# Upper bound of the per-expert cut-off search: double-buffered thresholds and a running minimum of failed thresholds

A Trainium2 kernel in raw Bass, reviewed for correctness before it was run.

## The reference

~~~python
import numpy as np
import jax
import jax.numpy as jnp
def _softmax(x, axis=-1):
    return jax.nn.softmax(x, axis=axis)
def _gelu(x):
    return jax.nn.gelu(x, approximate=True)
def _silu(x):
    return jax.nn.silu(x)
def _sigmoid(x):
    return jax.nn.sigmoid(x)
def _layernorm(x, axis=-1, eps=1e-05):
    m = jnp.mean(x, axis=axis, keepdims=True)
    v = jnp.var(x, axis=axis, keepdims=True)
    return (x - m) / jnp.sqrt(v + eps)
def _scatter_add(tgt, idx, src, axis=0):
    return tgt.at[idx].add(src)
def _segment_sum(src, seg, n):
    return jax.ops.segment_sum(src, seg, n)
kernel_name = 'mk_audio_tower_d1_tok_audfeat512_r4_913191'
def setup_inputs(seed: int=0):
    np.random.seed(seed)
    _w = jnp.asarray
    def _rec_inputs():
        import jax
        import jax.numpy as jnp
        _rk = jax.random.key(seed)
        x = -0.000520686 + 1.00062 * jax.random.normal(jax.random.fold_in(_rk, 1), (16, 32, 750), jnp.float32)
        return x
    x = _rec_inputs()
    def _L0_tok_setup():
        import jax, jax.numpy as jnp
        import numpy as np
        ALPHA = 0.1
        def ewma(y, alpha=ALPHA):
            y_t = jnp.swapaxes(y, 0, 1)
            def step(carry, xt):
                c = alpha * xt + (1.0 - alpha) * carry
                return (c, c)
            _, out = jax.lax.scan(step, y_t[0], y_t[1:])
            out = jnp.concatenate([y_t[:1], out], axis=0)
            return jnp.swapaxes(out, 0, 1)
        key = jax.random.key(seed)
        k1, k2, k3, k4, k5 = jax.random.split(key, 5)
        B, C, T, D = (32, 32, 512, 128)
        x = jax.random.normal(k1, (B, C, T), dtype=jnp.float32)
        W_ve = jax.random.normal(k2, (D, C), dtype=jnp.float32) * (1.0 / np.sqrt(C))
        b_ve = jax.random.normal(k3, (D,), dtype=jnp.float32) * 0.01
        W_lin = jax.random.normal(k4, (D, D), dtype=jnp.float32) * (1.0 / np.sqrt(D))
        b_lin = jax.random.normal(k5, (D,), dtype=jnp.float32) * 0.01
        return {'x': x, 'W_ve': W_ve, 'b_ve': b_ve, 'W_lin': W_lin, 'b_lin': b_lin}
    _L0_tok_all = _L0_tok_setup()
    _L0_tok_in = {k: v for k, v in _L0_tok_all.items() if k in ('W_ve', 'b_ve', 'W_lin', 'b_lin')}
    del _L0_tok_all
    def _L0_attn_setup():
        import jax, jax.numpy as jnp
        import numpy as np
        import math
        HEADS = 8
        key = jax.random.key(seed)
        ks = jax.random.split(key, 9)
        B, T, E = (2, 512, 128)
        s = 1.0 / math.sqrt(E)
        return {'x': jax.random.normal(ks[0], (B, T, E), jnp.float32), 'wq': jax.random.normal(ks[1], (E, E), jnp.float32) * s, 'bq': jax.random.normal(ks[2], (E,), jnp.float32) * s, 'wk': jax.random.normal(ks[3], (E, E), jnp.float32) * s, 'bk': jax.random.normal(ks[4], (E,), jnp.float32) * s, 'wv': jax.random.normal(ks[5], (E, E), jnp.float32) * s, 'bv': jax.random.normal(ks[6], (E,), jnp.float32) * s, 'wg': jax.random.normal(ks[7], (E, E), jnp.float32) * s, 'bg': jax.random.normal(ks[8], (E,), jnp.float32) * s}
    _L0_attn_all = _L0_attn_setup()
    _L0_attn_in = {k: v for k, v in _L0_attn_all.items() if k in ('wq', 'bq', 'wk', 'bk', 'wv', 'bv', 'wg', 'bg')}
    del _L0_attn_all
    def _L0_ffn_setup():
        import jax, jax.numpy as jnp
        import numpy as np
        B, T, D = (4, 2048, 128)
        E, F, CAP = (8, 512, 1024)
        key = jax.random.key(seed)
        ks = jax.random.split(key, 6)
        s = 0.02
        return {'x': jax.random.normal(ks[0], (B, T, D), dtype=jnp.float32), 'Wr': jax.random.normal(ks[1], (D, E), dtype=jnp.float32) * s, 'W1': jax.random.normal(ks[2], (E, D, F), dtype=jnp.float32) * s, 'b1': jax.random.normal(ks[3], (E, F), dtype=jnp.float32) * s, 'W2': jax.random.normal(ks[4], (E, F, D), dtype=jnp.float32) * s, 'b2': jax.random.normal(ks[5], (E, D), dtype=jnp.float32) * s}
    _L0_ffn_all = _L0_ffn_setup()
    _L0_ffn_in = {k: v for k, v in _L0_ffn_all.items() if k in ('Wr', 'W1', 'b1', 'W2', 'b2')}
    del _L0_ffn_all
    return {'x': x, 'L0_tok_W_ve': _L0_tok_in['W_ve'], 'L0_tok_b_ve': _L0_tok_in['b_ve'], 'L0_tok_W_lin': _L0_tok_in['W_lin'], 'L0_tok_b_lin': _L0_tok_in['b_lin'], 'L0_attn_wq': _L0_attn_in['wq'], 'L0_attn_bq': _L0_attn_in['bq'], 'L0_attn_wk': _L0_attn_in['wk'], 'L0_attn_bk': _L0_attn_in['bk'], 'L0_attn_wv': _L0_attn_in['wv'], 'L0_attn_bv': _L0_attn_in['bv'], 'L0_attn_wg': _L0_attn_in['wg'], 'L0_attn_bg': _L0_attn_in['bg'], 'L0_ffn_Wr': _L0_ffn_in['Wr'], 'L0_ffn_W1': _L0_ffn_in['W1'], 'L0_ffn_b1': _L0_ffn_in['b1'], 'L0_ffn_W2': _L0_ffn_in['W2'], 'L0_ffn_b2': _L0_ffn_in['b2']}
def reference(x, L0_tok_W_ve, L0_tok_b_ve, L0_tok_W_lin, L0_tok_b_lin, L0_attn_wq, L0_attn_bq, L0_attn_wk, L0_attn_bk, L0_attn_wv, L0_attn_bv, L0_attn_wg, L0_attn_bg, L0_ffn_Wr, L0_ffn_W1, L0_ffn_b1, L0_ffn_W2, L0_ffn_b2):
    import jax
    import jax.numpy as jnp
    def _L0_tok_ref(x, W_ve, b_ve, W_lin, b_lin):
        import jax, jax.numpy as jnp
        import numpy as np
        ALPHA = 0.1
        def ewma(y, alpha=ALPHA):
            y_t = jnp.swapaxes(y, 0, 1)
            def step(carry, xt):
                c = alpha * xt + (1.0 - alpha) * carry
                return (c, c)
            _, out = jax.lax.scan(step, y_t[0], y_t[1:])
            out = jnp.concatenate([y_t[:1], out], axis=0)
            return jnp.swapaxes(out, 0, 1)
        xt = jnp.transpose(x, (0, 2, 1))
        B, T, C = xt.shape
        x_diff = jnp.concatenate([jnp.zeros((B, 1, C), dtype=xt.dtype), xt[:, 1:, :] - xt[:, :-1, :]], axis=1)
        x_emb = jnp.einsum('btc,dc->btd', x_diff, W_ve) + b_ve
        x_lr = ewma(x_emb)
        x_rl = jnp.flip(ewma(jnp.flip(x_emb, axis=1)), axis=1)
        x_smooth = (x_lr + x_rl) * 0.5
        return jnp.einsum('btd,ed->bte', x_smooth, W_lin) + b_lin
    def _L0_attn_ref(x, wq, bq, wk, bk, wv, bv, wg, bg):
        import jax, jax.numpy as jnp
        import numpy as np
        import math
        HEADS = 8
        B, T, E = x.shape
        H = HEADS
        D = E // H
        gammas = 1.0 - 2.0 ** (-5.0 - jnp.arange(H, dtype=jnp.float32))
        q = (x @ wq.T + bq).reshape(B, T, H, D)
        k = (x @ wk.T + bk).reshape(B, T, H, D)
        v = (x @ wv.T + bv).reshape(B, T, H, D)
        idx = jnp.arange(T)
        rel = idx[None, :] - idx[:, None]
        decay = jnp.where(rel[None] >= 0, gammas[:, None, None] ** rel[None].astype(jnp.float32), 0.0)
        scores = jnp.einsum('bihd,bjhd->bhij', q, k) / math.sqrt(D)
        scores = scores * decay[None]
        out = jnp.einsum('bhij,bjhd->bihd', scores, v).reshape(B, T, E)
        gate = jax.nn.silu(x @ wg.T + bg)
        return gate * out
    def _L0_ffn_ref(x, Wr, W1, b1, W2, b2):
        import jax, jax.numpy as jnp
        import numpy as np
        B, T, D = (4, 2048, 128)
        E, F, CAP = (8, 512, 1024)
        Bb, Tt, Dd = x.shape
        N = Bb * Tt
        C = min(CAP, N)
        x_flat = x.reshape(N, Dd)
        logits = x_flat @ Wr
        probs = jax.nn.softmax(logits, axis=0)
        vals, idx = jax.lax.top_k(probs.T, C)
        selected = x_flat[idx]
        h = jax.nn.gelu(jnp.einsum('ecd,edf->ecf', selected, W1) + b1[:, None, :], approximate=False)
        out_e = jnp.einsum('ecf,efd->ecd', h, W2) + b2[:, None, :]
        weighted = vals[..., None] * out_e
        output = jnp.zeros_like(x_flat).at[idx.reshape(-1)].add(weighted.reshape(-1, Dd))
        return output.reshape(Bb, Tt, Dd)
    h = _L0_tok_ref(x, L0_tok_W_ve, L0_tok_b_ve, L0_tok_W_lin, L0_tok_b_lin)
    h = h + _L0_attn_ref(_layernorm(h, axis=-1), L0_attn_wq, L0_attn_bq, L0_attn_wk, L0_attn_bk, L0_attn_wv, L0_attn_bv, L0_attn_wg, L0_attn_bg)
    h = h + _L0_ffn_ref(_layernorm(h, axis=-1), L0_ffn_Wr, L0_ffn_W1, L0_ffn_b1, L0_ffn_W2, L0_ffn_b2)
    return h
_drawn_inputs = setup_inputs
def setup_inputs(seed=0):
    import zlib
    import numpy as np
    out = dict(_drawn_inputs(seed))
    spreads = {}
    factors = {'L0_ffn_Wr': 64.0,
     'L0_ffn_W1': 64.0,
     'L0_ffn_b1': 200.0,
     'L0_ffn_W2': 64.0,
     'L0_ffn_b2': 200.0}
    for name, (base, spread) in spreads.items():
        noise = np.random.default_rng([zlib.crc32(name.encode()), seed]).standard_normal(out[name].shape)
        drawn = base * np.exp(spread * noise) if base else spread * noise
        out[name] = jnp.asarray(drawn.astype(out[name].dtype))
    for name, factor in factors.items():
        out[name] = (out[name] * factor).astype(out[name].dtype)
    return out
~~~

## The kernel before

This version passed the check below.

Parts that the change does not touch are left out, as marked.

~~~python
from contextlib import ExitStack
import numpy as np
import concourse.bass as bass
from concourse import mybir
F32 = mybir.dt.float32
BF16 = mybir.dt.bfloat16
I32 = mybir.dt.int32
U32 = mybir.dt.uint32
ALU = mybir.AluOpType
ACT = mybir.ActivationFunctionType
AX_X = mybir.AxisListType.X
B, CH, T, D = 16, 32, 750, 128
H, DH = 8, 16
C = 125
NC = T // C
HALF = NC // 2
N = B * T
E, F, CAP = 8, 512, 1024
FT = F // 128
G = CAP // 128
TILES = N // C
RUN = 4
RUNS = TILES // RUN
ROW = D + E
ALPHA = 0.1
EPS = 1e-5
ROUNDS = 16
DVE_PART = 500
HOT_PARTS = 3
UNROLL = 4
class Item:
    def __init__(self, no, pair, slot):
        self.no, self.pair, self.slot = no, pair, slot
def item(no):
    return Item(no, no // 2, no % 2)
UNITS = ["x0", "x1", "o0", "o1", "q0", "a5", "q1", "k0", "k1", "a4", "g0", "g1", "h0", "a3",
         "t0", "t1", "v0", "v1", "a2", "h1", "b0", "b1", "lg", "a1", "s0", "s1", "lt", "a0"]
BANKS = 4
OF_ITEM = {"o": -1, "b": -1, "l": -1, "a": 0, "h": 2}
def bank_of(unit):
    return UNITS.index(unit) % BANKS
def before_in_bank(step, unit):
    at = UNITS.index(unit)
    while True:
        at -= BANKS
        if at < 0:
            at, step = at + len(UNITS), step - 1
        if isinstance(step, int) and step < -2:
            return None, None
        former = UNITS[at]
        no = step + OF_ITEM.get(former[0], 1)
        if not isinstance(no, int) or 0 <= no < B:
            return former, no
def early(it, n):
    return it is not None and isinstance(it.no, int) and it.no < n
CONSTS = {}
FIRST = 256
def constants():
    p = np.arange(128)
    head = p // DH
    gamma = 1.0 - 2.0 ** (-5.0 - head.astype(np.float64))
    i = np.arange(C)
    parts = {
# ... lines 64 to 73 left out
        "expert_of": (p[:, None] % E == np.arange(E)[None, :]),
        "k_of": np.broadcast_to(np.arange(1, 4)[None, :], (128, 3)),
        "same_twice": 2.0 * (p[:, None] % E == p[None, :] % E),
        "sign_base": np.broadcast_to(np.array([0, T - DVE_PART, T])[None, :], (128, 3)),
        "partition": p[:, None],
        "even_odd": np.concatenate([np.broadcast_to(head % 2 == k, (128, 128)) for k in range(2)], axis=1),
# ... lines 80 to 87 left out
    for name, a in parts.items():
        CONSTS[name] = (at, a.shape[1])
        at += a.shape[1]
        cols.append(a.astype(np.float32))
    return np.ascontiguousarray(np.concatenate(cols, axis=1))
def program(nc, x, w_ve, b_ve, w_lin, b_lin, wq, bq, wk, bk, wv, bv, wg, bg, wr, w1, b1, w2, b2,
            consts, out):
    constants()
    smooth_dram = nc.dram_tensor("smooth_dram", (B, CH, T), F32).ap()
    rows_dram = nc.dram_tensor("rows_dram", (N, ROW), F32).ap()
# ... lines 98 to 102 left out
    with ExitStack() as ctx:
        def sb(name, shape, dt=F32):
            return ctx.enter_context(nc.sbuf_tensor(name, shape, dt))
        def psum(name, shape, dt=F32):
            return ctx.enter_context(nc.psum_tensor(name, shape, dt))
        def sem(name):
            return ctx.enter_context(nc.semaphore(name))
        cst = sb("cst", [128, consts.shape[1]])
        numbers16 = sb("numbers16", [128, (128 + G) * RUN + TILES], BF16)
        def const(name, rows=128):
            at, n = CONSTS[name]
            return cst[0:rows, at:at + n]
        ident = const("ident")
        logits = sb("logits", [C, NC, B * E])
        w_col = sb("w_col", [128, 3])
# ... lines 118 to 129 left out
        def s1(name, shape, dt=F32):
            return stage1.enter_context(nc.sbuf_tensor(name, shape, dt))
# ... lines 132 to 161 left out
        def p1(name, shape):
            return stage1.enter_context(nc.psum_tensor(name, shape, F32))
# ... lines 164 to 200 left out
        def chunk(c):
            return slice(c * C, (c + 1) * C)
        def items_of_loop(i, odd):
            if odd:
                return (i * 2 + 1, Item(i * 2, i, 0), Item(i * 2 + 1, i, 1), Item(i * 2 + 2, i + 1, 0),
                        Item(i * 2 + 3, i + 1, 1))
            return (i * 2, Item(i * 2 - 1, i - 1, 1), Item(i * 2, i, 0), Item(i * 2 + 1, i, 1),
                    Item(i * 2 + 2, i + 1, 0))
        def all_steps(eng, step):
# ... lines 210 to 264 left out
        def _(pe):
# ... lines 266 to 269 left out
            pe.matmul(bank[2][CH:CH + 1, D:2 * D], bve_in[:, :], lin_T[:, :], start=True, stop=False,
                      skip_group_check=True)
            pe.matmul(bank[2][CH:CH + 1, D:2 * D], const("ones")[0:1, 0:1], blin_in[:, :], start=False, stop=True,
                      skip_group_check=True).then_inc(setup_pe, 1)
            pe.wait_ge(consts_in, 16 * 10)
# ... lines 275 to 442 left out
        def _(act):
# ... lines 444 to 453 left out
            def step(n, before, own, after, coming):
# ... lines 455 to 480 left out
                if after:
                    if not early(after, 2):
                        act.wait_ge(read["a0"], after.no - 1)
                    for k in range(2):
                        act.wait_ge(filled[f"g{k}"], after.no + 1)
                        act.activation(gate[after.slot][:, k * HALF * C:(k + 1) * HALF * C],
                                       bank[bank_of(f"g{k}")][:, 0:HALF * C], ACT.Silu,
                                       bias=w_col[:, 2:3]).then_inc(read[f"g{k}"], 1)
                if coming:
                    if not early(coming, 2):
# ... lines 491 to 518 left out
        def _(pool):
# ... lines 520 to 522 left out
            def step(n, before, own, after, coming):
                def high_mask(c):
                    if not after:
                        return
                    done = own.no * NC + (NC - 1 - c)
                    pool.wait_ge(high_copied, done + 1)
                    p = prob[c % 2][:, H // 2:H, :]
                    pool.tensor_tensor(p, p, const("keep", C).unsqueeze(1).broadcast_to([C, H // 2, C]),
                                       ALU.mult).then_inc(high_masked, 1)
                def inverse_root(moments_ready, done, m, r):
                    pool.wait_ge(moments_ready, done)
                    return pool.tensor_tensor(r[:, :], m[:, :, 1], const("half", C), ALU.pow)
                def split_values(k):
                    if k == 0:
# ... lines 537 to 540 left out
                    pool.tensor_tensor(v_split[after.slot][:, cs, :, :],
                                       v_tok[after.slot][:, cs, :].unsqueeze(2).broadcast_to([C, HALF, 2, D]),
                                       const("even_odd", C).rearrange("p (w d) -> p w d", w=2).unsqueeze(1)
                                       .broadcast_to([C, HALF, 2, D]), ALU.mult).then_inc(v_split_done, 1)
                if own:
# ... lines 546 to 552 left out
                if after:
                    pool.wait_ge(read["q0"], after.no + 1)
                    pool.wait_ge(read["q1"], after.no + 1)
                    pool.tensor_tensor(q_odd[after.slot][:, :], q_dec[after.slot][:, :],
                                       const("odd_head").broadcast_to([D, T]), ALU.mult).then_inc(q_odd_done, 1)
                if own:
                    high_mask(1)
# ... lines 560 to 569 left out
        def _(dve):
# ... lines 571 to 573 left out
            def smooth_part(j):
# ... lines 575 to 580 left out
                dve.wait_ge(scan_step, 5 * j + 3)
                dve.tensor_tensor_scan(fwd[:, :], keep9[:, :], scaled[:, :], 0.0, ALU.mult, ALU.add).then_inc(scan_step, 1)
                dve.wait_ge(scan_step, 5 * j + 4)
                dve.tensor_scalar(scaled[:, T - 1:T], diff[:, T - 1:T], 0.5, None, ALU.mult).then_inc(scan_step, 1)
                dve.wait_ge(scan_step, 5 * j + 5)
                dve.tensor_tensor_scan(bwd[:, ::-1], keep9[:, :], scaled[:, ::-1], 0.0, ALU.mult,
                                       ALU.add).then_inc(scan_step, 1)
                dve.wait_ge(scan_step, 5 * j + 6)
                dve.tensor_tensor(smooth[:, j, :], fwd[:, :], bwd[:, :], ALU.add).then_inc(smooth_done, 1)
            smooth_part(0)
            smooth_part(1)
            def step(n, before, own, after, coming):
                def low_scores(c):
                    dve.wait_ge(low_scored, own.no * NC + (NC - c))
                    prob_free(dve, own, c)
                    keep = const("keep", C).unsqueeze(1).unsqueeze(1).broadcast_to([C, 2, 2, C])
                    dve.tensor_tensor(prob[c % 2][:, 0:H // 2, :].rearrange("p (g e) i -> p g e i", e=2),
                                      ps_score[0:C, 0:2, 0:2 * C].rearrange("p g (e i) -> p g e i", e=2),
# ... lines 599 to 604 left out
                def state_products(k):
                    lo, hi = ((1, NC - 1), (0, 1))[k]
                    dve.wait_ge(filled[f"s{k}"], after.no + 1)
                    dve.tensor_tensor(state[after.slot][:, lo:hi, :],
                                      bank[bank_of(f"s{k}")][:, 0:(hi - lo) * D].rearrange("p (c d) -> p c d", d=D),
                                      const("block_decay").unsqueeze(1).broadcast_to([D, hi - lo, D]),
                                      ALU.mult).then_inc(read[f"s{k}"], 1)
                def states():
                    st = state[own.slot]
                    dve.wait_ge(read["s1"], own.no + 1)
                    for k, c in enumerate(range(NC - 3, -1, -1)):
                        if k:
                            dve.wait_ge(state_step, own.no * (NC - 3) + k)
                        i = dve.scalar_tensor_tensor(st[:, c, :], st[:, c + 1, :], const("chunk_decay"), st[:, c, :],
                                                     ALU.mult, ALU.add)
                        i.then_inc(state_done if c == 0 else state_step, 1)
                def gated_out(c):
# ... lines 622 to 628 left out
                def residual():
# ... lines 630 to 632 left out
                    for k in range(2):
                        cs = slice(k * HALF, (k + 1) * HALF)
                        dve.wait_ge(filled[f"o{k}"], before.no + 1)
                        dve.tensor_tensor(h2_sb[before.slot][:, cs, :],
                                          bank[bank_of(f"o{k}")][0:C, 0:HALF * D].rearrange("p (c d) -> p c d", d=D),
                                          h_kept[:, cs, :], ALU.add).then_inc(read[f"o{k}"], 1)
                def norm_stats(src, st, st_done, mo, mo_step, no):
                    for c in range(NC):
# ... lines 641 to 647 left out
                    dve.wait_ge(mo_step, 2 * no + 1)
                    dve.tensor_scalar(mo[:, :, 1], mo[:, :, 1], EPS, None, ALU.add).then_inc(mo_step, 1)
                def normalise(dst, src, mo, r, r_done, done, no):
                    dve.wait_ge(r_done, no + 1)
# ... lines 652 to 654 left out
                    i.then_inc(done, 1)
                def projected(unit, k, dst, bias, decay):
                    b = bank_of(unit)
                    dve.wait_ge(filled[unit], after.no + 1)
                    cols = slice(k * HALF * C, (k + 1) * HALF * C)
                    dve.scalar_tensor_tensor(
                        dst[:, cols].rearrange("p (c i) -> p c i", i=C),
                        bank[b][:, 0:HALF * C].rearrange("p (c i) -> p c i", i=C), bias,
                        decay.unsqueeze(1).broadcast_to([128, HALF, C]), ALU.add, ALU.mult).then_inc(read[unit], 1)
                if own:
                    low_scores(5)
# ... lines 666 to 668 left out
                if after:
                    if not early(after, 2):
                        dve.wait_ge(filled["a0"], after.no - 1)
                    projected("q0", 0, q_dec[after.slot], w_col[:, 0:1], const("q_decay"))
                if own:
                    low_scores(4)
                    gated_out(5)
                if after:
                    projected("q1", 1, q_dec[after.slot], w_col[:, 0:1], const("q_decay"))
                    for k in range(2):
                        projected(f"k{k}", k, k_dec[after.slot], w_col[:, 1:2], const("k_decay"))
                if own:
                    low_scores(3)
# ... lines 682 to 695 left out
                if after:
                    for k in range(2):
                        dve.wait_ge(filled[f"v{k}"], after.no + 1)
                        dve.tensor_tensor(v_tok[after.slot][:, k * HALF:(k + 1) * HALF, :],
                                          bank[bank_of(f"v{k}")][0:C, 0:HALF * D].rearrange("p (c d) -> p c d", d=D),
                                          v_bias[:, :].unsqueeze(1).broadcast_to([C, HALF, D]), ALU.add
                                          ).then_inc(read[f"v{k}"], 1)
                if own:
# ... lines 704 to 717 left out
                    normalise(xn, h_sb[coming.slot], moments, rstd, rstd_done, xn_done, coming.no)
                    if early(coming, 1):
                        smooth_part(2)
                if before:
                    dve.wait_ge(filled["lt"], before.no + 1)
                    lg = bank[bank_of("lt")][0:C, 0:NC * 32].rearrange("p (c e) -> p c e", e=32)[:, :, 0:E]
                    dve.tensor_copy(row_sb[before.slot][:, :, D:ROW], lg).then_inc(logits_done, 1)
                    dve.tensor_copy(logits[:, :, bass.ds(before.no * E, E)], lg).then_inc(read["lt"], 1)
                if own:
                    gated_out(0)
            all_steps(dve, step)
        stage1.close()
        def s2(name, shape, dt=F32):
            return ctx.enter_context(nc.sbuf_tensor(name, shape, dt))
        lg_rows = s2("lg_rows", [128, T])
        scratch = s2("scratch", [128, T])
        scratch_part = s2("scratch_part", [128, DVE_PART])
        scratch_act = s2("scratch_act", [128, T])
        scratch_act_part = s2("scratch_act_part", [128, T - DVE_PART])
        row_ends = s2("row_ends", [128, 2])
        ends = s2("ends", [1, 2, E])
        ends_all = s2("ends_all", [128, 2, E])
        ends_sel = s2("ends_sel", [128, 2, E])
        top_low = s2("top_low", [128, 2])
        neg_top = s2("neg_top", [128, 1 + E])
        exp_sum = s2("exp_sum", [128, 1])
        exp_sums = s2("exp_sums", [128, E])
        inv_sum = s2("inv_sum", [128, E])
        low = s2("low", [128, 1])
        width = [s2(f"width{k}", [128, 1]) for k in range(2)]
        thresholds = s2("thresholds", [128, 3])
        counts = s2("counts", [128, 2])
        sign_sums = s2("sign_sums", [128, 2])
        passed = s2("passed", [128, 3])
        n_passed = s2("n_passed", [128, 1])
        high = s2("high", [128, 1])
        sure = s2("sure", [128, T])
        band = s2("band", [128, T])
        offsets = s2("offsets", [128, 2])
        sure_rank = s2("sure_rank", [128, T])
        band_rank = s2("band_rank", [128, T])
        place = s2("place", [128, T])
        place_tok = s2("place_tok", [C, E, TILES], I32)
        block_int = s2("block_int", [C, E, TILES], I32)
        slot_int = s2("slot_int", [C, E, TILES], I32)
        block16 = s2("block16", [C, E, TILES], BF16)
        slot16 = s2("slot16", [C, E, TILES], BF16)
        slot_hot = [s2(f"slot_hot{k}", [C, RUNS, 128, RUN], BF16) for k in range(2)]
        block_hot = s2("block_hot", [C, RUNS, G, RUN], BF16)
        block_val = [s2(f"block_val{k}", [C, RUNS, 2 * G, RUN], BF16) for k in range(2)]
        carrier = s2("carrier", [1, 1])
        idx_tile = s2("idx_tile", [128, G])
        idx = [s2(f"idx{k}", [128, G], U32) for k in range(2)]
        idx_add = [s2(f"idx_add{k}", [128, G], U32) for k in range(2)]
        taken = [s2(f"taken{k}", [128, G, ROW]) for k in range(2)]
        takenT = s2("takenT", [D, CAP])
        hidden = s2("hidden", [128, FT, CAP])
        weight_exp = s2("weight_exp", [128, G])
        weight = s2("weight", [128, G])
        y_sum = s2("y_sum", [128, G, D])
        y = [s2(f"y{k}", [128, G, D]) for k in range(2)]
        w1_sb = [s2(f"w1_sb{k}", [D, F]) for k in range(2)]
        w2_sb = [s2(f"w2_sb{k}", [128, FT, D]) for k in range(2)]
        b1_sb = [s2(f"b1_sb{k}", [128, FT]) for k in range(2)]
        b2_sb = [s2(f"b2_sb{k}", [128, D]) for k in range(2)]
        banks = [psum(f"bank2_{k}", [128, 512]) for k in range(8)]
        ps_idx, ps_T, ps_H, ps_Y = banks[0], banks[1:3], banks[3:6], banks[6:8]
        turned = sem("turned")
        lg_copied = sem("lg_copied")
        dve_step = sem("dve_step")
        ends_turned = sem("ends_turned")
        ends_done = sem("ends_done")
# ... lines 790 to 794 left out
        inverse_done = sem("inverse_done")
        thresholds_set = sem("thresholds_set")
        counted_dve = sem("counted_dve")
        counted_act = sem("counted_act")
        totals_done = sem("totals_done")
        round_step = sem("round_step")
        rows_ranked = sem("rows_ranked")
        offsets_done = sem("offsets_done")
# ... lines 803 to 825 left out
        def final(it, last):
            return last and it.slot == 1
        def parts(it, last):
            if final(it, last):
                return (0, 4, ps_Y[0]), (4, 6, ps_Y[1]), (6, 8, ps_T[0])
            return (0, 4, ps_Y[0]), (4, 8, ps_Y[1])
        def all_experts(eng, step):
            step(item(0), False)
# ... lines 834 to 860 left out
        def _(pe):
            for c in range(NC):
                m = pe.transpose(banks[c // HALF][:, chunk(c % HALF)], logits[:, c, :], ident[0:C, 0:C])
                if c % HALF == HALF - 1:
                    m.then_inc(turned, 1)
            pe.wait_ge(dve_step, 2)
            for k in range(2):
                m = pe.transpose(banks[2][0:1, k * 128:(k + 1) * 128], row_ends[:, k:k + 1], ident)
            m.then_inc(ends_turned, 1)
            pe.wait_ge(ends_done, 2)
            pe.matmul(banks[3][:, 0:2 * E], const("ones")[0:1, :], ends[:, :, :].rearrange("p k e -> p (k e)"),
                      start=True, stop=True).then_inc(ends_spread, 1)
            with pe.Fori(0, ROUNDS // UNROLL) as i:
                for j in range(UNROLL):
                    r = i * UNROLL + j
                    pe.wait_ge(thresholds_set, r + 1)
                    pe.matmul(banks[5][:, 0:3], const("same_expert"), const("sign_base"), start=True, stop=False,
                              skip_group_check=True)
                    pe.wait_ge(counted_act, r + 1)
                    pe.matmul(banks[5][:, 1:3], const("same_expert"), sign_sums[:, :], start=False, stop=False,
                              skip_group_check=True)
                    pe.wait_ge(counted_dve, r + 1)
                    pe.matmul(banks[5][:, 0:2], const("same_twice"), counts[:, :], start=False, stop=True,
                              skip_group_check=True).then_inc(totals_done, 1)
            pe.wait_ge(rows_ranked, 1)
            pe.matmul(banks[4][:, 0:1], const("earlier_row"), sure_rank[:, T - 1:T], start=True, stop=True)
            pe.matmul(banks[4][:, 1:2], const("earlier_row"), band_rank[:, T - 1:T], start=True, stop=False,
                      skip_group_check=True)
            pe.matmul(banks[4][:, 1:2], const("same_expert"), sure_rank[:, T - 1:T], start=False, stop=True,
                      skip_group_check=True).then_inc(offsets_done, 1)
            pe.wait_ge(place_done, 1)
# ... lines 892 to 905 left out
            pe.wait_ge(exp_sums_done, 1)
            pe.matmul(banks[4][:, 0:E], const("ones"), exp_sums[:, :], start=True, stop=True).then_inc(sums_spread, 1)
            pe.wait_ge(inverse_done, 1)
            def step(it, last):
# ... lines 910 to 916 left out
                if not early(it, 1) and not final(it, last):
                    index(Item(it.no + 1, it.pair + it.slot, 1 - it.slot))
                pe.wait_ge(weights_in[it.slot], it.pair * 64 + 64)
                for u in range(2 * FT):
                    k, f = u // FT, u % FT
                    if u == 2:
                        turn(1)
                    if u == 4 and early(it, 1):
                        index(item(1))
                    if f == 0:
                        pe.wait_ge(takenT_done, it.no * 2 + k + 1)
                    pe.wait_ge(hidden_done, it.no * 8 + max(u - 2, 0))
                    pe.matmul(ps_H[u % 3][:, :], w1_sb[it.slot][:, f * 128:(f + 1) * 128],
                              takenT[:, k * 512:(k + 1) * 512], start=True, stop=True).then_inc(hidden_ps, 1)
                for lo, hi, ps in parts(it, last):
                    pe.wait_ge(hidden_done, it.no * 8 + 4 + lo // 4 * 4)
                    pe.wait_ge(y_done, it.no * 2)
                    for g in range(lo, hi):
                        for f in range(FT):
                            m = pe.matmul(ps[:, (g - lo) * D:(g - lo + 1) * D], hidden[:, f, g * 128:(g + 1) * 128],
                                          w2_sb[it.slot][:, f, :], start=(f == 0), stop=(f == FT - 1),
                                          skip_group_check=True)
                    m.then_inc(y_ps, 1)
            all_experts(pe, step)
        @block.scalar
        def _(act):
            with act.Fori(0, ROUNDS // UNROLL) as i:
                for j in range(UNROLL):
                    r = i * UNROLL + j
                    act.wait_ge(thresholds_set, r + 1)
                    act.activation(scratch_act[:, :], lg_rows[:, :], ACT.Sign, bias=thresholds[:, 2:3], scale=-1.0,
                                   accum_out=sign_sums[:, 1:2])
                    act.activation(scratch_act_part[:, :], lg_rows[:, DVE_PART:T], ACT.Sign, bias=thresholds[:, 1:2],
                                   scale=-1.0, accum_out=sign_sums[:, 0:1]).then_inc(counted_act, 1)
            act.wait_ge(top_done, 1)
            act.wait_ge(counted_act, ROUNDS)
            act.activation(scratch_act[:, :], lg_rows[:, :], ACT.Exp, bias=neg_top[:, 0:1],
                           accum_out=exp_sum[:, :]).then_inc(exp_done, 1)
            def weights_of(it):
                for half in range(2):
                    act.wait_ge(taken_in[it.slot][half], it.pair * 64 + 64)
                act.wait_ge(weight_done, it.no)
                act.activation(weight_exp[:, :], taken[it.slot][:, :, bass.ds(it.no + D, 1)].rearrange("p g a -> p (g a)"),
                               ACT.Exp, bias=neg_top[:, bass.ds(it.no + 1, 1)]).then_inc(weight_step, 1)
            def step(it, last):
                def copy_turned(k):
                    act.wait_ge(taken_turned, it.no * 2 + k + 1)
                    act.wait_ge(hidden_ps, it.no * 8)
                    act.copy(takenT[:, k * 512:(k + 1) * 512], ps_T[k][:, :]).then_inc(takenT_done, 1)
                copy_turned(0)
                act.wait_ge(weights_in[it.slot], it.pair * 64 + 64)
                act.wait_ge(y_ps, it.no * 2)
                for u in range(2 * FT):
                    if u == 2:
                        copy_turned(1)
                    act.wait_ge(hidden_ps, it.no * 8 + u + 1)
                    k, f = u // FT, u % FT
                    act.activation(hidden[:, f, k * 512:(k + 1) * 512], ps_H[u % 3][:, :], ACT.Gelu,
                                   bias=b1_sb[it.slot][:, f:f + 1]).then_inc(hidden_done, 1)
                if early(it, 1):
                    weights_of(it)
                if not final(it, last):
                    weights_of(Item(it.no + 1, it.pair + it.slot, 1 - it.slot))
            all_experts(act, step)
        @block.gpsimd
        def _(pool):
            last_token = pool.to_reg(N - 1)
            def carry_waits(count):
                pool.wait_ge(carried, count)
                pool.tensor_tensor(carrier[:, :], const("ones")[0:1, 0:1], const("ones")[0:1, 0:1],
                                   ALU.mult).then_inc(carried, 1)
            def take(it):
# ... lines 989 to 1002 left out
            def step(it, last):
# ... lines 1004 to 1006 left out
                for k, (lo, hi, _) in enumerate(parts(it, last)):
# ... lines 1008 to 1011 left out
                    for g in range(lo, hi):
                        pool.indirect_dma_start(
                            out=out_rows[:, :], out_offset=bass.IndirectOffsetOnAxis(ap=idx_add[it.slot][:, g:g + 1], axis=0),
                            in_=y[it.slot][:, g, :], in_offset=None, bounds_check=last_token, oob_is_err=True,
                            compute_op=ALU.add).then_inc(added[it.slot], 16)
            all_experts(pool, step)
            for k in range(2):
                pool.wait_ge(added[k], E // 2 * 128)
        @block.vector
        def _(dve):
            dve.tensor_copy(numbers16[:, :], const("numbers"))
            for k in range(2):
                dve.wait_ge(turned, k + 1)
                dve.tensor_copy(lg_rows[:, k * HALF * C:(k + 1) * HALF * C], banks[k][:, 0:HALF * C]
                                ).then_inc(lg_copied, 1)
            dve.wait_ge(lg_copied, 2)
            dve.tensor_reduce(row_ends[:, 0:1], lg_rows[:, :], AX_X, ALU.max).then_inc(dve_step, 1)
            dve.tensor_reduce(row_ends[:, 1:2], lg_rows[:, :], AX_X, ALU.min).then_inc(dve_step, 1)
            dve.wait_ge(ends_turned, 1)
            for k, op in enumerate((ALU.max, ALU.min)):
                dve.tensor_reduce(ends[:, k, :], banks[2][0:1, k * 128:(k + 1) * 128].rearrange("p (b e) -> p e b", e=E),
                                  AX_X, op).then_inc(ends_done, 1)
            dve.wait_ge(ends_spread, 1)
            dve.tensor_copy(ends_all[:, :, :].rearrange("p k e -> p (k e)"), banks[3][:, 0:2 * E]).then_inc(dve_step, 1)
            dve.wait_ge(dve_step, 3)
            dve.tensor_tensor(ends_sel[:, :, :], ends_all[:, :, :],
                              const("expert_of").unsqueeze(1).broadcast_to([128, 2, E]), ALU.mult).then_inc(dve_step, 1)
            dve.tensor_scalar(neg_top[:, 1:1 + E], ends_all[:, 0, :], -1.0, None, ALU.mult)
            dve.wait_ge(dve_step, 4)
            dve.tensor_reduce(top_low[:, :], ends_sel[:, :, :], AX_X, ALU.add).then_inc(dve_step, 1)
            dve.wait_ge(dve_step, 5)
            dve.tensor_scalar(neg_top[:, 0:1], top_low[:, 0:1], -1.0, None, ALU.mult).then_inc(top_done, 1)
            dve.tensor_tensor(width[1][:, :], top_low[:, 0:1], top_low[:, 1:2], ALU.subtract).then_inc(dve_step, 1)
            dve.tensor_copy(low[:, :], top_low[:, 1:2])
            dve.wait_ge(dve_step, 6)
            dve.tensor_scalar(width[0][:, :], width[1][:, :], 0.25, None, ALU.mult).then_inc(dve_step, 1)
            dve.wait_ge(dve_step, 7)
            def next_thresholds(w):
                return dve.scalar_tensor_tensor(thresholds[:, :], const("k_of"), w[:, 0:1],
                                                low[:, 0:1].broadcast_to([128, 3]), ALU.mult, ALU.add)
            next_thresholds(width[0]).then_inc(thresholds_set, 1)
            with dve.Fori(0, ROUNDS // UNROLL) as i:
                for j in range(UNROLL):
                    r = i * UNROLL + j
                    now, narrower = width[j % 2], width[1 - j % 2]
                    dve.wait_ge(thresholds_set, r + 1)
                    dve.tensor_scalar(scratch[:, :], lg_rows[:, :], thresholds[:, 0:1], None, ALU.is_lt, ALU.add,
                                      accum_out=counts[:, 0:1])
                    dve.tensor_scalar(scratch_part[:, :], lg_rows[:, 0:DVE_PART], thresholds[:, 1:2], None, ALU.is_lt,
                                      ALU.add, accum_out=counts[:, 1:2]).then_inc(counted_dve, 1)
                    dve.tensor_scalar(narrower[:, :], now[:, :], 0.25, None, ALU.mult)
                    dve.wait_ge(totals_done, r + 1)
                    dve.tensor_scalar(passed[:, :], banks[5][:, 0:3], float(2 * (N - CAP)), None, ALU.is_le, ALU.add,
                                      accum_out=n_passed[:, :]).then_inc(round_step, 1)
                    dve.wait_ge(round_step, r * 2 + 1)
                    dve.scalar_tensor_tensor(low[:, :], n_passed[:, :], now[:, 0:1], low[:, :], ALU.mult,
                                             ALU.add).then_inc(round_step, 1)
                    dve.wait_ge(round_step, r * 2 + 2)
                    next_thresholds(narrower).then_inc(thresholds_set, 1)
            dve.scalar_tensor_tensor(high[:, :], width[0][:, :], 4.0, low[:, :], ALU.mult, ALU.add).then_inc(dve_step, 1)
            dve.wait_ge(dve_step, 8)
            dve.tensor_scalar(sure[:, :], lg_rows[:, :], high[:, 0:1], None, ALU.is_gt).then_inc(dve_step, 1)
            dve.wait_ge(dve_step, 9)
            dve.scalar_tensor_tensor(band[:, :], lg_rows[:, :], low[:, 0:1], sure[:, :], ALU.is_ge,
                                     ALU.subtract).then_inc(dve_step, 1)
            ones = const("ones")[:, 0:1].broadcast_to([128, T])
            dve.tensor_tensor_scan(sure_rank[:, :], ones, sure[:, :], 0.0, ALU.mult, ALU.add)
            dve.wait_ge(dve_step, 10)
            dve.tensor_tensor_scan(band_rank[:, :], ones, band[:, :], 0.0, ALU.mult, ALU.add).then_inc(rows_ranked, 1)
            dve.wait_ge(offsets_done, 1)
            dve.tensor_copy(offsets[:, :], banks[4][:, 0:2]).then_inc(dve_step, 1)
            dve.wait_ge(dve_step, 11)
            dve.scalar_tensor_tensor(sure_rank[:, :], sure_rank[:, :], offsets[:, 0:1], sure[:, :], ALU.add, ALU.mult)
            dve.scalar_tensor_tensor(band_rank[:, :], band_rank[:, :], offsets[:, 1:2], band[:, :], ALU.add,
                                     ALU.mult).then_inc(dve_step, 1)
            dve.wait_ge(dve_step, 12)
            dve.scalar_tensor_tensor(place[:, :], sure_rank[:, :], -1.0, band_rank[:, :], ALU.add,
                                     ALU.add).then_inc(place_done, 1)
            def split_places(lo, hi, step):
                for k, (first, last) in enumerate(((0, 4), (4, NC))):
                    dve.wait_ge(place_turned, k + 1)
                    dve.tensor_copy(place_tok[:, lo:hi, first * B:last * B],
                                    banks[6 + k][0:C, 0:(last - first) * 128].rearrange("p (t e) -> p e t", e=E)[:, lo:hi, :]
                                    ).then_inc(split_step, 1)
                mine = slice(lo, hi)
                dve.wait_ge(split_step, step + 2)
                dve.tensor_scalar(block_int[:, mine, :], place_tok[:, mine, :], 7, None, ALU.arith_shift_right)
                dve.tensor_scalar(slot_int[:, mine, :], place_tok[:, mine, :], 127, None,
                                  ALU.bitwise_and).then_inc(split_step, 1)
                dve.wait_ge(split_step, step + 3)
                dve.tensor_copy(block16[:, mine, :], block_int[:, mine, :])
                dve.tensor_copy(slot16[:, mine, :], slot_int[:, mine, :]).then_inc(split_step, 1)
# ... lines 1104 to 1109 left out
            def hot(it):
# ... lines 1111 to 1118 left out
                dve.wait_ge(hot_step, it.no + 1)
                dve.tensor_scalar(block_val[it.slot][:, :, 0:G, :], block_hot[:, :, :, :], const("partition", C), None,
                                  ALU.mult)
                dve.tensor_tensor(block_val[it.slot][:, :, G:2 * G, :], block_hot[:, :, :, :],
# ... lines 1123 to 1128 left out
            def list_out(it):
# ... lines 1130 to 1135 left out
                dve.wait_ge(idx_step, it.no + 1)
                dve.tensor_tensor(idx[it.slot][:, :], idx_tile[:, :], ps_idx[:, 0:G], ALU.add).then_inc(idx_done, 1)
            split_places(0, 1, 0)
            hot(item(0))
            list_out(item(0))
            split_places(1, E, 4)
            dve.wait_ge(exp_done, 1)
            dve.tensor_scalar(exp_sums[:, :], const("expert_of"), exp_sum[:, 0:1], None, ALU.mult).then_inc(exp_sums_done, 1)
            dve.wait_ge(sums_spread, 1)
            dve.reciprocal(inv_sum[:, :], banks[4][:, 0:E]).then_inc(inverse_done, 1)
            hot(item(1))
            def step(it, last):
# ... lines 1148 to 1160 left out
                for k, (lo, hi, ps) in enumerate(parts(it, last)):
                    dve.wait_ge(y_ps, it.no * 2 + k + 1)
                    dve.tensor_tensor(y_sum[:, lo:hi, :], ps[:, 0:(hi - lo) * D].rearrange("p (g d) -> p g d", d=D),
                                      b2_sb[it.slot][:, :].unsqueeze(1).broadcast_to([128, hi - lo, D]), ALU.add
                                      ).then_inc(y_step, 1)
                    dve.wait_ge(y_step, it.no * 2 + k + 1)
# ... lines 1167 to 1170 left out
_INS = ["x", "L0_tok_W_ve", "L0_tok_b_ve", "L0_tok_W_lin", "L0_tok_b_lin", "L0_attn_wq", "L0_attn_bq", "L0_attn_wk",
        "L0_attn_bk", "L0_attn_wv", "L0_attn_bv", "L0_attn_wg", "L0_attn_bg", "L0_ffn_Wr", "L0_ffn_W1", "L0_ffn_b1",
        "L0_ffn_W2", "L0_ffn_b2"]
def kernel(**inputs):
# ... lines 1175 to 1182 left out
    for name, a in data.items():
        arrays[f"in_{name}"] = a
        args.append(nc.dram_tensor(f"in_{name}", a.shape, mybir.dt.from_np(a.dtype), kind="ExternalInput").ap())
    args.append(nc.dram_tensor("out", (B, T, D), F32, kind="ExternalOutput").ap())
    program(nc, *args)
    r = run_bass_kernel_spmd(nc, [arrays], core_ids=[0])
    return r.results[0]["out"]
~~~

## The change

The sixteen-round four-way search for each expert's cut-off used to rebuild its upper bound as `low` plus a multiple of the last width. This version keeps the smallest threshold that was actually tested and failed, so the upper bound is always a number whose count is known. The thresholds are double-buffered by round parity, so the previous round's set can be folded into the minimum while the PE gathers the current totals. The final `sure` mask compares the logits with this tested bound.

~~~diff
--- before.py
+++ after.py
@@ -26,8 +26,9 @@
 EPS = 1e-5
 ROUNDS = 16
 DVE_PART = 500
 HOT_PARTS = 3
+BIG = 3e38
 UNROLL = 4
 class Item:
     def __init__(self, no, pair, slot):
         self.no, self.pair, self.slot = no, pair, slot
@@ -744,14 +745,14 @@
         exp_sums = s2("exp_sums", [128, E])
         inv_sum = s2("inv_sum", [128, E])
         low = s2("low", [128, 1])
         width = [s2(f"width{k}", [128, 1]) for k in range(2)]
-        thresholds = s2("thresholds", [128, 3])
+        thresholds = [s2(f"thresholds{k}", [128, 3]) for k in range(2)]
+        not_left = s2("not_left", [128, 4])
         counts = s2("counts", [128, 2])
         sign_sums = s2("sign_sums", [128, 2])
         passed = s2("passed", [128, 3])
         n_passed = s2("n_passed", [128, 1])
-        high = s2("high", [128, 1])
         sure = s2("sure", [128, T])
         band = s2("band", [128, T])
         offsets = s2("offsets", [128, 2])
         sure_rank = s2("sure_rank", [128, T])
@@ -943,11 +944,11 @@
             with act.Fori(0, ROUNDS // UNROLL) as i:
                 for j in range(UNROLL):
                     r = i * UNROLL + j
                     act.wait_ge(thresholds_set, r + 1)
-                    act.activation(scratch_act[:, :], lg_rows[:, :], ACT.Sign, bias=thresholds[:, 2:3], scale=-1.0,
+                    act.activation(scratch_act[:, :], lg_rows[:, :], ACT.Sign, bias=thresholds[j % 2][:, 2:3], scale=-1.0,
                                    accum_out=sign_sums[:, 1:2])
-                    act.activation(scratch_act_part[:, :], lg_rows[:, DVE_PART:T], ACT.Sign, bias=thresholds[:, 1:2],
+                    act.activation(scratch_act_part[:, :], lg_rows[:, DVE_PART:T], ACT.Sign, bias=thresholds[j % 2][:, 1:2],
                                    scale=-1.0, accum_out=sign_sums[:, 0:1]).then_inc(counted_act, 1)
             act.wait_ge(top_done, 1)
             act.wait_ge(counted_act, ROUNDS)
             act.activation(scratch_act[:, :], lg_rows[:, :], ACT.Exp, bias=neg_top[:, 0:1],
@@ -1045,33 +1046,42 @@
             dve.tensor_copy(low[:, :], top_low[:, 1:2])
             dve.wait_ge(dve_step, 6)
             dve.tensor_scalar(width[0][:, :], width[1][:, :], 0.25, None, ALU.mult).then_inc(dve_step, 1)
             dve.wait_ge(dve_step, 7)
-            def next_thresholds(w):
-                return dve.scalar_tensor_tensor(thresholds[:, :], const("k_of"), w[:, 0:1],
+            def next_thresholds(k, w):
+                return dve.scalar_tensor_tensor(thresholds[k][:, :], const("k_of"), w[:, 0:1],
                                                 low[:, 0:1].broadcast_to([128, 3]), ALU.mult, ALU.add)
-            next_thresholds(width[0]).then_inc(thresholds_set, 1)
+            def tighten(k, step):
+                dve.scalar_tensor_tensor(not_left[:, 0:3], passed[:, :], BIG, thresholds[k][:, :], ALU.mult,
+                                         ALU.add).then_inc(round_step, 1)
+                dve.wait_ge(round_step, step)
+                return dve.tensor_reduce(not_left[:, 3:4], not_left[:, :], AX_X, ALU.min)
+            dve.memset(passed[:, :], 1.0)
+            dve.memset(thresholds[1][:, :], 0.0)
+            dve.tensor_copy(not_left[:, 3:4], top_low[:, 0:1])
+            next_thresholds(0, width[0]).then_inc(thresholds_set, 1)
             with dve.Fori(0, ROUNDS // UNROLL) as i:
                 for j in range(UNROLL):
                     r = i * UNROLL + j
                     now, narrower = width[j % 2], width[1 - j % 2]
                     dve.wait_ge(thresholds_set, r + 1)
-                    dve.tensor_scalar(scratch[:, :], lg_rows[:, :], thresholds[:, 0:1], None, ALU.is_lt, ALU.add,
+                    dve.tensor_scalar(scratch[:, :], lg_rows[:, :], thresholds[j % 2][:, 0:1], None, ALU.is_lt, ALU.add,
                                       accum_out=counts[:, 0:1])
-                    dve.tensor_scalar(scratch_part[:, :], lg_rows[:, 0:DVE_PART], thresholds[:, 1:2], None, ALU.is_lt,
+                    dve.tensor_scalar(scratch_part[:, :], lg_rows[:, 0:DVE_PART], thresholds[j % 2][:, 1:2], None, ALU.is_lt,
                                       ALU.add, accum_out=counts[:, 1:2]).then_inc(counted_dve, 1)
                     dve.tensor_scalar(narrower[:, :], now[:, :], 0.25, None, ALU.mult)
+                    tighten(1 - j % 2, r * 4 + 1).then_inc(round_step, 1)
                     dve.wait_ge(totals_done, r + 1)
                     dve.tensor_scalar(passed[:, :], banks[5][:, 0:3], float(2 * (N - CAP)), None, ALU.is_le, ALU.add,
                                       accum_out=n_passed[:, :]).then_inc(round_step, 1)
-                    dve.wait_ge(round_step, r * 2 + 1)
+                    dve.wait_ge(round_step, r * 4 + 3)
                     dve.scalar_tensor_tensor(low[:, :], n_passed[:, :], now[:, 0:1], low[:, :], ALU.mult,
                                              ALU.add).then_inc(round_step, 1)
-                    dve.wait_ge(round_step, r * 2 + 2)
-                    next_thresholds(narrower).then_inc(thresholds_set, 1)
-            dve.scalar_tensor_tensor(high[:, :], width[0][:, :], 4.0, low[:, :], ALU.mult, ALU.add).then_inc(dve_step, 1)
+                    dve.wait_ge(round_step, r * 4 + 4)
+                    next_thresholds(1 - j % 2, narrower).then_inc(thresholds_set, 1)
+            tighten(1, ROUNDS * 4 + 1).then_inc(dve_step, 1)
             dve.wait_ge(dve_step, 8)
-            dve.tensor_scalar(sure[:, :], lg_rows[:, :], high[:, 0:1], None, ALU.is_gt).then_inc(dve_step, 1)
+            dve.tensor_scalar(sure[:, :], lg_rows[:, :], not_left[:, 3:4], None, ALU.is_gt).then_inc(dve_step, 1)
             dve.wait_ge(dve_step, 9)
             dve.scalar_tensor_tensor(band[:, :], lg_rows[:, :], low[:, 0:1], sure[:, :], ALU.is_ge,
                                      ALU.subtract).then_inc(dve_step, 1)
             ones = const("ones")[:, 0:1].broadcast_to([128, T])
~~~

## The check

The check is the build for the chip, then a run in the instruction-level simulator with its race detector on. The run must end, and the outputs must be finite and agree with the reference within bounds. The ways it can end:

A. it passes
B. a data race: two accesses to the same memory (SBUF, PSUM or DRAM) that nothing orders, a PSUM bank conflict among them
C. a semaphore race: a wait that different increments can meet, or an increment or clear that is not ordered with a wait and can change what the wait sees
D. deadlock or hang: instructions wait on each other for ever, whether the build finds the cycle, the simulator stops, or the run times out
E. NaN or inf turns up in an output or on the way
F. wrong values: finite, but they differ from the reference by more than the check allows
G. a read of memory that was never written or still holds another tile's data, or an access out of bounds
H. the build refuses the kernel: no space, an operand or instruction that the hardware rules do not allow, or a check of the builder such as low-precision accumulation
I. the chip stops the program with an error

## The review, before the run

**`round_step` counts.** Each round now makes four increments: the `scalar_tensor_tensor` in `tighten`, its `tensor_reduce`, the `passed` instruction and the `low` update. Round r starts at 4r. The waits are `r * 4 + 1` after the first, `r * 4 + 3` after `passed`, and `r * 4 + 4` after `low`. After 16 rounds the value is 64, and the tail `tighten(1, ROUNDS * 4 + 1)` raises it to 65 and waits for 65. All increments shown come from the DVE in order, so no other increment can meet a wait.

**`dve_step`.** It stands at 7 before the loop. The final reduce makes 8, as the removed `high` instruction did, and `dve.wait_ge(dve_step, 8)` still matches.

**Parity of `thresholds`.** Round r reads `thresholds[j % 2]`. `UNROLL` is 4, so parity holds across trips. `tighten(1 - j % 2, ...)` pairs the old `passed` with the previous round's thresholds. In round 0 that pair is the memsets, 1.0 and 0.0, giving 3e38 three times. After round 15 (j = 3) the live set is `thresholds[1]`, and the tail uses index 1. The extra `next_thresholds` of the last round goes to index 0 and damages nothing.

**ACT against DVE on `thresholds`.** In round r the DVE overwrites `thresholds[1 - j % 2]`, which ACT read in round r-1. It first waits `totals_done >= r + 1`, and the PE reaches that only after `counted_act >= r + 1`. ACT reads the new set only after `thresholds_set`. Both directions are ordered.

**Same-engine order.** The memsets and the copy into `not_left[:, 3:4]` precede the instruction that raises `thresholds_set`, which the DVE awaits. `passed` is rewritten only after the wait that follows its read in `tighten`. The next write of `not_left[:, 0:3]` follows the `r * 4 + 3` wait, which covers the last reduce. `sure` reads after `dve_step` 8.

**Uninitialised reads.** Columns 0 to 2 of `not_left` are written before every reduce, and column 3 is seeded with the top logit.

**Range.** `passed * BIG + threshold` is at most about 3e38, below the fp32 limit of 3.4e38, so it stays finite. A failed entry gives exactly the threshold, since 0 * BIG is 0.

**Selection logic.** Column 2, and column 1 over its ACT part, count an equal logit as half through Sign. A failure means lt + eq/2 > N - CAP, so fewer than CAP logits are strictly above that threshold. `ALU.is_gt` therefore keeps `sure` below CAP. A pass means at least CAP logits are at or above it. Hence low <= cut-off <= `not_left`, and `band` is 0 or 1.

`low` and the thresholds use the same product and add, so `low` equals a tested value. The band holds logits in [low, high]. The logit spread is roughly 14.5 (`Wr` deviation 1.28 times sqrt 128). The width after 16 rounds is far below one ulp, so the bounds are about one ulp apart. Neighbouring logits near the cut lie roughly 0.008 apart, so the same tokens should be chosen as before.

**In-place reduce.** `not_left[:, 3:4]` is both the last input element and the output of the `tensor_reduce`. The Trainium skill (VectorE: DVE Perf Modes) puts the trouble with partly overlapping operands in the two-port modes, and says `tensor_reduce` has only the 1x program. The single result is written after its inputs are read.

**Least trust.** The element output of `passed` was never read before; only `accum_out` was. It must hold the plain `is_le` result, not a running sum. The accumulator leaves through a separate read, and an add with no second scalar leaves the element alone, so 0 or 1 is expected. A running sum would turn failed entries into 3e38 and give a wrong bound.

**Space and shapes.** Only a few dozen bytes per partition are added. All operands are fp32 from partition 0. No remaining use of `high` or of `thresholds` as a single tensor is visible.

Chances: A 90%, B 2%, C 1%, D 1%, E 1%, F 3%, G 0.5%, H 1%, I 0.5%.

Forecast: A

## The result

The version passed the check.

## Why

The version holds because the change carries two sets of thresholds, one accumulated minimum and a longer semaphore sequence through the loop, and all three agree with each other.

**Counts.** Each round raises `round_step` four times: the multiply-add in `tighten`, its reduce, the `passed` instruction and the `low` update. Round r starts at 4r, and `r * 4 + 1`, `r * 4 + 3` and `r * 4 + 4` each name the increment just before the wait. Sixteen rounds end at 64, and `tighten(1, ROUNDS * 4 + 1)` waits for 65. Had the old `r * 2 + 1` stayed, the wait after `passed` would already be met in every round, since `tighten` alone brings round 0 to 2. `low` could then be computed from an unfinished `n_passed`.

**Pairing of mask and thresholds.** At the top of round r, `passed` still belongs to round r-1, whose thresholds sit in `thresholds[1 - j % 2]`. They survive until `next_thresholds(1 - j % 2, narrower)` at the end of round r. The fold stands before `dve.wait_ge(totals_done, r + 1)` and before `passed` is rewritten. Moved below that rewrite with the same index, it would join new results to old thresholds.

**Round 0.** `dve.memset(passed[:, :], 1.0)` makes the fold give 3e38 in three columns, so the seed from `top_low[:, 0:1]` wins. With 0.0 there, the zeros in `thresholds[1]` would count as a failed threshold. Only 1024 of 12000 tokens are kept, so the cut probably lies above zero. `sure` could then hold more than CAP tokens.

**ACT against the overwrite.** ACT reads a set in round r-1, and the DVE rewrites it in round r after `totals_done >= r + 1`. The PE raises that only after `pe.wait_ge(counted_act, r + 1)`, and `counted_act` is raised by the second ACT pass of each round.

**Same-engine order.** The reduce follows `dve.wait_ge(round_step, step)`. The next fold follows the `r * 4 + 3` wait, which covers the earlier reduce. The tail reduce raises `dve_step` to 8, which `sure` awaits.

**Numbers.** `BIG` is 3e38, under the fp32 limit of about 3.4e38, and adding a threshold does not move it. A constant of 4e38 would overflow. A failed entry is 0 times `BIG` plus the threshold, which is exact. `low` advances by the same product and add that formed the thresholds, so it lands on a tested value.

**What is not settled.** Within the check's bounds, the pass rules out a harmful upper bound for these inputs, and in particular one well below the cut. It does not show that the bound was tight. If `low` is exact to about one ulp and no logits tie, a bound that is too high only moves tokens from `sure` to `band`. The union is still the logits at or above `low`. A fold that never registered a failure could therefore have passed too. No run with ties at the cut is shown.

## On a chip

The pass leaves open whether the chip handles the reduce whose output `not_left[:, 3:4]` is also its last input, and whether ACT's Sign returns exactly 0 on an equal logit as the half-count needs. For the first, the Trainium skill (VectorE: DVE Perf Modes) gives `tensor_reduce` only the 1× program and ties overlap trouble to the two-port modes, but it reports no measurement of an in-place reduce; for the second, nothing shown decides. The same-engine read-after-write cases rest on the code's own waits.

## The review in hindsight

The forecast was right. The deciding step was the parity trace: round 0 meets the two memsets, the live set after round 15 is `thresholds[1]`, and the tail uses index 1. Together with the count from 4r to 65, it closed two ways in which this change could have broken the loop.

Two points were loose. The review said a running sum in `passed` "would turn failed entries into 3e38 and give a wrong bound". A running sum after two passes would be 2, and 2 times `BIG` is 6e38, which overflows fp32. The risk there was also inf, not only a wrong bound.

The review also did not ask what a too-high bound would do to the output. The line that forms `band` from `low` and `sure` shows that such a bound mostly moves tokens between the two masks. A running sum in the element output of `passed`, named as the place of least trust, was therefore less dangerous for wrong values than the text suggests. Agreement with the reference is weak evidence against it; the inf it would make in a round with two passes, which the check lists under E, is the stronger sign.

## What to carry to other kernels

When a loop folds the previous round's result into a running value, write out which buffer index holds that round's operands at the first round, a middle round and the tail after the loop. Recount every wait on a semaphore whose increments per round change, including waits after the loop. Check that the initial contents are neutral under the fold and that a masking constant times its largest mask stays in range. Ask also whether the output depends on the new value at all, because a pass proves little about a bound that the result tolerates being loose.
